# A change to a kernel

A Trainium2 kernel in Tile for eight cores. Each change is traced through the code before it is run; then its result is given, and at the end why.

## The inputs

From the reference program:

~~~python
kernel_name = 'mk_sandwich_d1_jaxref_r4_e4b3e1'
~~~

The reference program's inputs, by name, type and shape, before any split over the cores:

~~~text
L0_attn_x: bfloat16 [8, 512, 256]
L0_attn_W_qkv: bfloat16 [768, 256]
L0_attn_W_o: bfloat16 [256, 256]
L0_attn_W_LTM: bfloat16 [16, 16, 16]
L0_attn_V_gs: bfloat16 [16]
L0_attn_V_T0: bfloat16 [16]
L0_attn_beta_tau: bfloat16 [16]
L0_attn_beta_gm: bfloat16 [16]
L0_attn_C_ch: bfloat16 [16]
L0_attn_gamma: bfloat16 [16]
L0_attn_alpha_ppd: bfloat16 [1]
L0_attn_IC_threshold: bfloat16 [1]
L0_ffn_W_fc: bfloat16 [1024, 256]
L0_ffn_W_proj: bfloat16 [256, 1024]
~~~

## The kernel

This version passes the check below.

~~~python
import ml_dtypes
import numpy as np
from concourse import mybir
from concourse.replica_groups import CoreAddress, get_dma_mask_from_physical, logical_to_physical_core_id
F32, F16, BF16 = mybir.dt.float32, mybir.dt.float16, mybir.dt.bfloat16
ALU = mybir.AluOpType
ACT = mybir.ActivationFunctionType
EPS = 1e-5
SCALE = 256.0
def input_shard_spec():
    eight = ("core_a", "core_b", "hbm")
    return {"L0_attn_x": (eight, None, None), "L0_ffn_W_fc": (eight, None), "L0_ffn_W_proj": (None, eight)}
def _spike_thresholds(beta=0.9, threshold=1.0, steps=5):
    f = np.float32
    def count(y):
        mem, n = f(0), 0
        for _ in range(steps):
            reset = f(1.0) if mem - f(threshold) > 0 else f(0.0)
            mem = f(f(f(beta) * mem) + y) - f(reset * f(threshold))
            n += int(mem - f(threshold) > 0)
        return n
    res = []
    for k in range(1, steps + 1):
        lo, hi = f(0), f(4)
        while True:
            mid = f((np.float64(lo) + np.float64(hi)) / 2)
            if mid <= lo or mid >= hi:
                break
            if count(mid) >= k:
                hi = mid
            else:
                lo = mid
        res.append(float(lo))
    return res
def _constants():
    p = np.arange(128)
    eye = np.eye(128)
    blk = (p[:, None] // 16 == p[None, :] // 16).astype(np.float64)
    perm = np.zeros((128, 128))
    perm[p, (p % 16) * 8 + p // 16] = 1
    ind = (p[:, None] % 16 == np.arange(16)[None, :]).astype(np.float64)
    mh = (p[:, None] // 16 == np.arange(8)[None, :]).astype(np.float64)
    sel = np.zeros((128, 4, 128))
    for g in range(2):
        sel[g * 8 + p % 8, g, p] = 1
        sel[g * 8 + p // 16, 2 + g, p] = 1
    cb = np.concatenate([eye, eye - blk / 16, blk / 16, perm, ind, mh], 1)
    dl, h = np.meshgrid(np.arange(4), np.arange(8), indexing="ij")
    me = ((p[:, None, None] // 8 % 4 == dl) & (p[:, None, None] % 8 == h)).reshape(128, 32)
    ch = np.concatenate([eye, np.repeat(me, 16, axis=1), mh], 1)
    cen = (np.eye(256) - 1 / 256).reshape(2, 128, 256).transpose(1, 0, 2).reshape(128, 512)
    return (cb.astype(ml_dtypes.bfloat16), np.concatenate([sel[:16], -sel[:16]]).reshape(32, 512).astype(ml_dtypes.bfloat16),
            ch.astype(np.float16), cen.astype(ml_dtypes.bfloat16))
ORDER = """
sg t1 pb E00 E01 XEb0 prb t2 Vp1 thS kx0 g1 t3 c2 t4 c4 C00 rc3p wP wP E10 thE C01 k0 c1 XEb1 v1 rc5p rc2p rc0p c3 Kp1
U00p C10 U01v E11 Qp0 c5 XEa1 c6 cfA P00 C11 U10v E20 P01 rc1p C20 E30 U11v U20p q0 S0 P10 ks1 P11 C30 kv1 G0 E21 S1
C21 kl1 XBp E40 P20 U30v kx1 U21v Qp1 C40 k1 G1 q1 XR P30 E31 P21 K01p Y0 C31 E41 K00p Z01 U31v U40p S2 C41 z01 wop
E50 P31 G2 U41p R0 C50 Z00 r01 A01 R1 S3 U50p z00 rc4a r00 A00 P40 wc G3 rc6p rc7a P41 tf E60 wf E51 C60 wo C51 E70
K03p K02p C70 E61 S4 K11p R2 C61 U51p U70v P50 woc E71 G4 Z03 R3 z03 C71 r03 K12v U61p P51 U60v Z02 A03 S5 z02 P60 Z11
z11 r02 U71p P70 G5 A02 P61 y0 Z12 S6 z12 Y1 R5 wm K13p r11 FB K10p G6 Z13 A11 z13 P71 R4 wm S7 Z10 R6 wm wm z10 G7
r13 r10 R7 r12 A13 A12 A10 y1
"""
ORDER2 = """
T0 T1 s0 T2 s1 c0 warm s2 c1 i0 i2 c2 l0 l2 i1 m0 m2 l1 o2 x2 k2 n2 o0 x0 k0 T3 n0 d2 d0 s3 t2 m1 t0 f2a o1 c3 k1 F21
f0a x1 n1 i3 d1 F00 l3 r21 m3 x3 t1 r00 F01 f1v h21a h00w F11 r01 o3 Y00 h11v k3 h01a F10 n3 Y01 d3 r10 t3 F20 y0 h10p
f3v a0 Y11 r20 b0 F30 p0 Y10 B0 r30 h20p C0 y1 h30a F31 a1 q0 Y21 b1 p1 r31 Y20 B1 g0 h31w e0 C1 y2 M0 Y31 a2 q1 N0 b2
p2 Y30 g1 e1 B2 y3 M1 C2 a3 N1 q2 b3 p3 g2 e2 B3 M2 C3 N2 q3 g3 e3 M3 N3
"""
def kernel(tc, ins, outs):
    nc = tc.nc
    x_in, out = ins["L0_attn_x"], outs[0]
    theta = _spike_thresholds()
    cb_np, sel_np, ch_np, cen_np = _constants()
    cb_d = nc.inline_tensor(cb_np, name="const_bf")
    sel_d = nc.inline_tensor(sel_np, name="const_sel")
    ch_d = nc.inline_tensor(ch_np, name="const_fp")
    cen_d = nc.inline_tensor(cen_np, name="const_cen")
    v, s, pe, gp = nc.vector, nc.scalar, nc.tensor, nc.gpsimd
    E = mybir.EngineType
    with (
        tc.sbuf_pool(name="res", bufs=1) as res,
        tc.sbuf_pool(name="wk", bufs=3) as wk,
        tc.sbuf_pool(name="w2", bufs=2) as w2,
        tc.sbuf_pool(name="w4", bufs=4) as w4,
    ):
      with (
        tc.psum_pool(name="pev", bufs=2) as pev,
        tc.psum_pool(name="pp", bufs=2) as pp,
        tc.psum_pool(name="ps", bufs=1) as ps,
        tc.psum_pool(name="py", bufs=1) as py,
      ):
        s.preload_act_table_set("natural_log_exp_and_others")
        def T(shape, dt, name):
            return res.tile(shape, dt, name=name)
        def bank(name="sm", dt=F32, shape=None):
            pool = {"sm": ps, "P": pp, "y": py, "ev": pev}[name]
            return pool.tile([128] + list(shape or [512]), dt, name=name)
        def ev():
            return pev.tile([128, 2, 512], F32, name="ev")
        zz = T([128, 512], F16, "zz")
        v.memset(zz[:], 0.0)
        xb = T([128, 4, 256], BF16, "xb")
        xv = x_in[:, :, :].rearrange("o (c j) d -> c (o j) d", j=4)
        wqkv = T([128, 6, 256], BF16, "wqkv")
        wqv = ins["L0_attn_W_qkv"][:, :].rearrange("(b p) d -> p b d", p=128)
        cb = T([128, cb_np.shape[1]], BF16, "cb")
        selt = T([128, 512], BF16, "selt")
        ch = T([128, ch_np.shape[1]], F16, "ch")
        cen = T([128, 2, 256], BF16, "cen")
        wn = T([128, 2, 16], BF16, "wn")
        pd = T([128, 1], BF16, "pd")
        pr = [T([128, 2], BF16, "pr0"), T([16, 4], BF16, "pr1")]
        for t in (selt, pd, pr[0]):
            v.memset(t[:], 0.0)
        wo = T([128, 2, 256], BF16, "wo")
        wfl = T([128, 4, 128], BF16, "wfl")
        def param(eng, i):
            n = ["V_gs", "V_T0", "beta_tau", "C_ch", "beta_gm", "gamma", "alpha_ppd", "IC_threshold"][i]
            src = ins["L0_attn_" + n][:].rearrange("(h o) -> h o", o=1)
            dst = pd[i * 16 : i * 16 + 16] if i < 2 else pr[0][0:16, i - 2 : i - 1] if i < 4 else pr[1][:, i - 4 : i - 3]
            eng.dma_start(out=dst, in_=src if i < 6 else src.broadcast_to([16, 1]))
        nc.sync.dma_start(out=xb[:, 0:2], in_=xv[:, 0:2])
        s.dma_start(out=xb[:, 2:4], in_=xv[:, 2:4])
        gp.dma_start(out=wn[:], in_=ins["L0_attn_W_LTM"][:, :, :].rearrange("(g h) d e -> (h d) g e", g=2))
        nc.sync.dma_start(out=wqkv[:, 2:6], in_=wqv[:, 2:6])
        param(gp, 4)
        param(s, 0)
        nc.sync.dma_start(out=cb[:], in_=cb_d[:, :])
        param(gp, 5)
        param(s, 1)
        param(s, 2)
        param(s, 3)
        nc.sync.dma_start(out=selt[0:32], in_=sel_d[:, :])
        nc.sync.dma_start(out=ch[:], in_=ch_d[:, :])
        nc.sync.dma_start(out=wqkv[:, 0:2], in_=wqv[:, 0:2])
        param(nc.sync, 6)
        param(nc.sync, 7)
        nc.sync.dma_start(out=wfl[:, 0:2], in_=ins["L0_ffn_W_fc"][:, :].rearrange("p (b d) -> p b d", b=2))
        nc.sync.dma_start(out=wfl[:, 2:4], in_=ins["L0_ffn_W_proj"][:, :].rearrange("(b p) d -> p b d", p=128))
        nc.sync.dma_start(out=wo[:], in_=ins["L0_attn_W_o"][:, :].rearrange("(b p) d -> p b d", p=128))
        nc.sync.dma_start(out=cen[:], in_=cen_d[:, :].rearrange("p (k d) -> p k d", k=2))
        identb, mcen, j16, permc, ind, mhb = (
            cb[:, 0:128], cb[:, 128:256], cb[:, 256:384], cb[:, 384:512], cb[:, 512:528], cb[:, 528:536])
        sel = selt[:].rearrange("p (q m) -> p q m", q=4)
        identh, mexp, mhh = ch[:, 0:128], ch[:, 128:640], ch[:, 640:648]
        XR = T([128, 4, 2, 4, 4, 4, 8], F16, "XR")
        rd = T([128, 4, 2, 16], F16, "rd")
        rp = T([128, 5, 2, 16], F32, "rp")
        rc4 = [T([128, 4, 128], F32, f"rc4_{u}") for u in range(8)]
        every = [T([128, 7, 256], BF16, f"every{j}") for j in range(4)]
        mine = [T([128, 256], BF16, f"mine{j}") for j in range(4)]
        wfp = T([128, 4, 128], F16, "wfp")
        wfT8 = T([128, 8, 512], F16, "wfT8")
        cc_ctx = tc.collective(replica_groups=[list(range(8))], shared_outs=[e[:] for e in every] + [wfT8[:]], sems=5)
        cc = cc_ctx.__enter__()
        order = tc.manual_schedule(engines={E.PE, E.DVE, E.Activation, E.Pool})
        order.__enter__()
        bd = T([128, 2, 8, 16], BF16, "bd")
        for g in range(2):
            gp.tensor_tensor(
                bd[:, g], mhb.unsqueeze(2).broadcast_to([128, 8, 16]), wn[:, g].unsqueeze(1).broadcast_to([128, 8, 16]), op=ALU.mult)
        gp.memset(XR[:].rearrange("p j g q l m h -> p (j g q l m h)").bitcast(mybir.dt.uint32), 0)
        mh = T([128, 8], F32, "mh")
        gp.tensor_copy(mh[:], mhb)
        gp.memset(rp[:, 0], 1.0)
        for t in rc4:
            gp.memset(t[:, :, 0:1], 0.0)
        def rstd_of(var, name, n, eps=EPS, scale=1.0):
            t = w2.tile([128, n], F32, name="ln_" + name)
            s.activation(t[:], var, ACT.Ln, bias=eps, scale=scale)
            r = w2.tile([128, n], F32, name="rs_" + name)
            s.activation(r[:], t[:], ACT.Exp, scale=-0.5)
            return r
        def warm(n, name=None):
            w = bank(name) if name else ev()[:, 0]
            for _ in range(n):
                pe.matmul(w[:], zz[:, 0:128], zz[:], start=True, stop=True)
        warm(8)
        st1 = T([128, 4, 6], F32, "st1")
        mv1 = T([128, 4, 2], F32, "mv1")
        rs1 = [None, None]
        for h in range(2):
            for j in (2 * h, 2 * h + 1):
                v.bn_stats(st1[:, j, :], xb[:, j, :])
            for j in (2 * h, 2 * h + 1):
                v.bn_aggr(mv1[:, j, :], st1[:, j, :])
            rs1[h] = rstd_of(mv1[:, 2 * h : 2 * h + 2, 1], "l1", 2)
        wqT = T([128, 2, 256], F16, "wqT")
        wkT = T([128, 2, 256], F16, "wkT")
        wvT = T([128, 2, 2, 16, 8], F16, "wvT")
        tk = bank(shape=[2, 256])
        for kt in range(2):
            for g in range(2):
                pe.matmul(tk[:, kt, g * 128 : (g + 1) * 128], wqkv[:, 2 + g, kt * 128 : (kt + 1) * 128], mcen, start=True, stop=True)
        s.copy(wkT[:], tk[:])
        tv = bank("ev", BF16, [4, 128])
        for kt in range(2):
            for g in range(2):
                pe.transpose(tv[:, kt * 2 + g, :], wqkv[:, 4 + g, kt * 128 : (kt + 1) * 128], identb)
        def per_head(dst, t):
            for i in range(4):
                pe.matmul(dst[:, i // 2, (i % 2) * 8 : (i % 2) * 8 + 4], sel[0:16, i, :], t[:], start=True, stop=True)
        pv_ps = bank("y", shape=[96])
        pvs = T([128, 96], F32, "pvs")
        prm_ps = pev.tile([128, 4, 2], F32, name="ev")
        V4p = pv_ps[:, 0:64].rearrange("p (a e) -> p a e", a=4)
        for i in range(4):
            pe.matmul(V4p[:, i, :], sel[:, i, :], pd[:, 0:1].broadcast_to([128, 16]), start=True, stop=False)
            if i < 2:
                pe.matmul(V4p[:, i, :], permc, wn[:, i], start=False, stop=True)
            else:
                pe.matmul(V4p[:, i, :], bd[:, i % 2].rearrange("p h e -> p (h e)"), ind, start=False, stop=True)
                pe.matmul(pv_ps[:, 32 + i * 16 : 48 + i * 16], bd[:, i % 2].rearrange("p h e -> p (h e)"), ind, start=True, stop=True)
        xn = T([128, 4, 256], F16, "xn")
        xnT = T([128, 2, 4, 128], F16, "xnT")
        tps = []
        for h in range(2):
            tps.append(bank("P", F16, [2, 2, 128]))
            for j in (2 * h, 2 * h + 1):
                v.tensor_scalar(xn[:, j, :], xb[:, j, :], mv1[:, j, 0:1], rs1[h][:, j % 2 : j % 2 + 1], op0=ALU.subtract, op1=ALU.mult)
                for kt in range(2):
                    pe.transpose(tps[h][:, kt, j % 2, :], xn[:, j, kt * 128 : (kt + 1) * 128], identh)
        for i in range(4):
            pe.matmul(prm_ps[:, i, :], sel[:, i, :], pr[0][:], start=True, stop=True)
        warm(2, "sm")
        V4 = pvs[:, 0:64].rearrange("p (a e) -> p a e", a=4)
        pv2 = pvs[:, 64:96].rearrange("p (a e) -> p a e", a=2)
        ab = T([128, 4, 16], F32, "ab")
        s.activation(ab[:], V4p, ACT.Abs)
        v.tensor_copy(pvs[:], pv_ps[:])
        s.activation(ab[:], ab[:], ACT.Exp, scale=-1.0)
        v.tensor_copy(xnT[:, :, 0:2, :], tps[0][:])
        s.activation(ab[:], ab[:], ACT.Ln, bias=1.0)
        s.copy(wvT[:].rearrange("p k g d h -> p (k g) d h"), tv[:].rearrange("p k (h d) -> p k d h", h=8))
        nbt = T([128, 4, 1], F32, "nbt")
        rC = T([128, 4, 1], F32, "rC")
        tau = T([128, 2, 1], F32, "tau")
        v.reciprocal(rC[:], prm_ps[:, :, 1:2])
        v.tensor_copy(xnT[:, :, 2:4, :], tps[1][:])
        v.scalar_tensor_tensor(nbt[:], prm_ps[:, :, 0:1], -1.0, rC[:], op0=ALU.mult, op1=ALU.mult)
        XE = [[T([128, 3, n, 16], F16, f"XE{g}{i}") for i, n in enumerate((8, 24))] for g in range(2)]
        def build_xe(g, i):
            n = (8, 24)[i]
            m = slice(0, 8) if i == 0 else slice(8, 32)
            v.tensor_tensor(
                XE[g][i][:],
                mexp.rearrange("p (m e) -> p m e", e=16)[:, m].unsqueeze(1).broadcast_to([128, 3, n, 16]),
                rd[:, 0:3, g].unsqueeze(2).broadcast_to([128, 3, n, 16]),
                op=ALU.mult,
            )
        def r_power(w):
            s.activation(rp[:, w], lnr[:, 2:4], ACT.Exp, scale=float(w))
        def project(lhs, t):
            for kt in range(2):
                pe.matmul(t, lhs(kt), xnT[:, kt].rearrange("p j c -> p (j c)"), start=kt == 0, stop=kt == 1)
        q16 = [T([128, 512], F16, f"q16_{g}") for g in range(2)]
        k16 = [T([128, 512], F16, f"k16_{g}") for g in range(2)]
        v16 = [T([128, 512], F16, f"v16_{g}") for g in range(2)]
        ksq = [T([128, 512], BF16, f"ksq_{g}") for g in range(2)]
        kps = [None, None]
        def b16(ap):
            return ap.broadcast_to([128, 4, 16])
        def bb(i):
            return prb[:, :, i : i + 1].broadcast_to([128, 2, 16])
        wB = T([128, 2, 16], F16, "wB")
        XW = T([128, 2, 16, 8], F16, "XW")
        gp.tensor_scalar(wB[:], pv2, SCALE, None, op0=ALU.mult)
        gp.tensor_tensor(
            XW[:].rearrange("p g d h -> p (g d) h"), wB[:].rearrange("p g d -> p (g d)").unsqueeze(2).broadcast_to([128, 32, 8]),
            mhh.unsqueeze(1).broadcast_to([128, 32, 8]), op=ALU.mult)
        vp0 = bank("P")
        project(lambda kt: wvT[:, kt, 0].rearrange("p d h -> p (d h)"), vp0[:])
        kps[0] = bank("y")
        project(lambda kt: wkT[:, kt, 0:128], kps[0][:])
        tq = bank(dt=BF16, shape=[2, 256])
        for kt in range(2):
            for g in range(2):
                pe.transpose(tq[:, kt, g * 128 : (g + 1) * 128], wqkv[:, g, kt * 128 : (kt + 1) * 128], identb)
        sp = T([128, 4, 16], F32, "sp")
        v.scalar_tensor_tensor(sp[:], V4, 0.0, ab[:], op0=ALU.max, op1=ALU.add)
        v.tensor_copy(tau[:], prm_ps[:, 2:4, 0:1])
        lnr = T([128, 4, 16], F32, "lnr")
        v.tensor_tensor(lnr[:], sp[:], b16(nbt[:]), op=ALU.mult)
        for j in range(3):
            s.activation(rd[:, j], lnr[:, 0:2], ACT.Exp, scale=float(3 - j))
        s.activation(ksq[0][:], kps[0][:], ACT.Square)
        v.tensor_copy(v16[0][:], vp0[:])
        kl = [None, None]
        def k_var(g, name):
            kv = bank(name)
            pe.matmul(kv[:], j16, ksq[g][:], start=True, stop=True)
            return kv
        def k_ln(g, kv):
            kl[g] = w2.tile([128, 512], F32, name="kl")
            s.activation(kl[g][:], kv[:], ACT.Ln, bias=EPS)
        warm(3, "P")
        kv0 = k_var(0, "P")
        for w in (4, 1, 2, 3):
            r_power(w)
        k_ln(0, kv0)
        build_xe(0, 0)
        v.tensor_copy(wqT[:], tq[:])
        prb = T([128, 2, 4], F32, "prb")
        sg = T([128, 2, 16], F32, "sg")
        th = T([128, 2, 16], F32, "th")
        gb = T([128, 2, 1], F32, "gb")
        cf = T([128, 2, 16], F32, "cf")
        CR = T([128, 5, 2, 16], F16, "CR")
        XB = T([128, 4, 2, 16, 8], F16, "XB")
        woT = T([128, 2, 256], F16, "woT")
        y16 = [T([128, 512], F16, f"y16_{g}") for g in range(2)]
        bk, ves, Us, Ps, Gs, qks, z16s, r16s, Ss = ({} for _ in range(9))
        def copy_bank(dst, key):
            s.copy(dst, bk[key][:])
        def pb():
            bk["pb"] = bank(shape=[2, 16])
            per_head(bk["pb"], pr[1])
        def prb_copy():
            v.tensor_copy(prb[:], bk["pb"][:, 1].rearrange("p (b i) -> p b i", i=8)[:, :, 0:4])
        def sg_exp():
            s.activation(sg[:], sg[:], ACT.Exp)
        def th_exp():
            s.activation(th[:], th[:], ACT.Exp, scale=2.0)
        tiny = {
            "sg": lambda: v.tensor_tensor(sg[:], V4[:, 2:4], sp[:, 2:4], op=ALU.subtract),
            "t1": lambda: v.tensor_tensor(th[:], sp[:, 2:4], tau[:].broadcast_to([128, 2, 16]), op=ALU.mult),
            "t2": lambda: v.tensor_tensor(th[:], th[:], bb(3), op=ALU.subtract),
            "t3": lambda: v.tensor_tensor(th[:], th[:], bb(2), op=ALU.mult),
            "t4": lambda: v.tensor_single_scalar(th[:], th[:], 30.0, op=ALU.min),
            "g1": lambda: v.scalar_tensor_tensor(gb[:], prb[:, :, 0:1], SCALE, prb[:, :, 1:2], op0=ALU.mult, op1=ALU.mult),
            "c1": lambda: v.tensor_scalar_add(th[:], th[:], 1.0),
            "c2": lambda: v.tensor_tensor(cf[:], sp[:, 2:4], sg[:], op=ALU.mult),
            "c3": lambda: v.reciprocal(th[:], th[:]),
            "c4": lambda: v.tensor_tensor(cf[:], cf[:], gb[:].broadcast_to([128, 2, 16]), op=ALU.mult),
            "c5": lambda: v.tensor_scalar(th[:], th[:], -2.0, 1.0, op0=ALU.mult, op1=ALU.add),
            "c6": lambda: v.tensor_tensor(cf[:], cf[:], th[:], op=ALU.mult),
            "cfA": lambda: v.tensor_tensor(CR[:], rp[:], cf[:].unsqueeze(1).broadcast_to([128, 5, 2, 16]), op=ALU.mult),
        }
        def build_xr():
            v.tensor_tensor(
                XR[:].rearrange("p j g q l m h -> p (j g q) (l m) h")[:, :, 0:16:5, :],
                CR[:, 1:5].rearrange("p w g (q l) -> p (w g q) l", l=4).unsqueeze(3).broadcast_to([128, 32, 4, 8]),
                mhh.unsqueeze(1).unsqueeze(1).broadcast_to([128, 32, 4, 8]), op=ALU.mult)
        def build_xb(eng):
            dst = XB[:].rearrange("p l g d h -> p (l g d) h")
            src = CR[:, 0:4].rearrange("p l g d -> p (l g d)")
            if eng == "a":
                for h in range(8):
                    s.activation(dst[:, :, h], src, ACT.Copy, scale=mh[:, h : h + 1])
            else:
                (gp if eng == "p" else v).tensor_tensor(
                    dst, src.unsqueeze(2).broadcast_to([128, 128, 8]), mhh.unsqueeze(1).broadcast_to([128, 128, 8]), op=ALU.mult)
        def build_rc4(u, on_pool):
            g, dl = divmod(u, 4)
            src = rp[:, 4, g].rearrange("p (q l) -> p q l", l=4)[:, :, dl : dl + 1].broadcast_to([128, 4, 127])
            (gp.tensor_copy if on_pool else s.copy)(rc4[u][:, :, 1:128], src)
        def proj(key, name, lhs):
            bk[key] = bank(name)
            project(lhs, bk[key][:])
        def k_square(g):
            s.activation(ksq[g][:], bk["K", g][:], ACT.Square)
        def k_exp(g):
            s.activation(kl[g][:], kl[g][:], ACT.Exp, scale=-0.5)
        def k_norm(g):
            v.tensor_tensor(k16[g][:], bk["K", g][:], kl[g][:], op=ALU.mult)
        def expand(u, i):
            g, dl = divmod(u, 4)
            e = bk["E", u, i] = ev()
            w, m = (XE[g][0], 0) if dl == 0 else (XE[g][1], dl * 8 - 8)
            for j in range(4):
                for q in (2 * i, 2 * i + 1):
                    pe.matmul(
                        e[:, q % 2, j * 128 : (j + 1) * 128],
                        w[q * 32 : (q + 1) * 32, j, m : m + 8].rearrange("p h e -> p (h e)") if j < 3
                        else mexp[q * 32 : (q + 1) * 32, dl * 128 : (dl + 1) * 128],
                        v16[g][q * 32 : (q + 1) * 32, j * 128 : (j + 1) * 128],
                        start=True, stop=True)
        def expand_copy(u, i):
            ves[u, i] = wk.tile([128, 2, 512], F16, name="ve", bufs=6)
            s.copy(ves[u, i][:], bk["E", u, i][:])
        def outer(u, i, on_pool):
            Us[u, i] = wk.tile([128, 2, 512], F16, name="U", bufs=7)
            (gp if on_pool else v).tensor_tensor(
                Us[u, i][:], ves[u, i][:], k16[u // 4][:].unsqueeze(1).broadcast_to([128, 2, 512]), op=ALU.mult)
        def state_mm(u, i):
            if u not in Ps:
                Ps[u] = bank("P")
            seg = Ps[u][:, i * 256 : (i + 1) * 256].rearrange("p (q c) -> p q c", q=2)
            pe.matmul(seg[:, :, 0], identh, zz[:, 0:2], start=True, stop=True, skip_group_check=True)
            for j in range(4):
                pe.matmul(
                    seg[:, :, 1:128], identh, Us[u, i][:, :, j * 128 : j * 128 + 127], start=j == 0, stop=j == 3,
                    skip_group_check=True)
        def scan(u):
            Ss[u] = wk.tile([128, 512], F16, name="S")
            v.tensor_tensor_scan(Ss[u][:], rc4[u][:].rearrange("p q c -> p (q c)"), Ps[u][:], 0.0, op0=ALU.mult, op1=ALU.add)
        def query(u):
            Gs[u] = wk.tile([128, 4, 4, 128], F16, name="G", bufs=3)
            v.tensor_tensor(
                Gs[u][:], Ss[u][:].rearrange("p (q c) -> p q c", q=4).unsqueeze(2).broadcast_to([128, 4, 4, 128]),
                q16[u // 4][:].rearrange("p (j c) -> p j c", j=4).unsqueeze(1).broadcast_to([128, 4, 4, 128]), op=ALU.mult)
        def readout(u):
            g, dl = divmod(u, 4)
            for j in range(4):
                for q in range(4):
                    pe.matmul(
                        bk["Y", g][q * 32 : (q + 1) * 32, j * 128 : (j + 1) * 128],
                        XR[:, j, g, q, dl].rearrange("p m h -> p (m h)"),
                        Gs[u][:, q, j, :], start=False, stop=dl == 3, skip_group_check=True)
        def lag_qk(g, l, on_pool):
            n = (4 - l) * 128
            qks[g, l] = wk.tile([128, 512], F16, name="qk")
            (gp if on_pool else v).tensor_tensor(qks[g, l][:, 0:n], q16[g][:, l * 128 : 512], k16[g][:, 0:n], op=ALU.mult)
        def lag_z(g, l):
            n = (4 - l) * 128
            bk["Z", g, l] = bank()
            pe.matmul(bk["Z", g, l][:, 0:n], XB[:, l, g].rearrange("p d h -> p (d h)"), qks[g, l][:, 0:n], start=True, stop=True)
        def lag_copy(g, l):
            n = (4 - l) * 128
            z16s[g, l] = wk.tile([128, 512], F16, name="z16")
            s.copy(z16s[g, l][:, 0:n], bk["Z", g, l][:, 0:n])
        def lag_r(g, l):
            n = (4 - l) * 128
            r16s[g, l] = wk.tile([128, 512], F16, name="r16")
            v.tensor_tensor(r16s[g, l][:, 0:n], z16s[g, l][:, 0:n], v16[g][:, 0:n], op=ALU.mult)
        def lag_acc(g, l):
            pe.matmul(bk["Y", g][:, l * 128 : 512], identh, r16s[g, l][:, 0 : 512 - l * 128], start=False, stop=False, skip_group_check=True)
        def open_y(g):
            bk["Y", g] = bank("y")
            pe.matmul(bk["Y", g][:], XW[:, g].rearrange("p d h -> p (d h)"), q16[g][:], start=True, stop=False, skip_group_check=True)
        def close_y(g):
            for h in range(2):
                sl = slice(h * 256, (h + 1) * 256)
                s.activation(y16[g][:, sl], bk["Y", g][:, sl], ACT.Copy, scale=1.0 / SCALE)
        wop = T([128, 4, 16, 8], BF16, "wop")
        def wo_t():
            to = bk["wo"] = bank(shape=[2, 256])
            for g in range(2):
                for b in range(2):
                    pe.matmul(
                        to[:, g, :], wop[:, b * 2 + g].rearrange("p d h -> p (d h)"), cen[:, b, :],
                        start=b == 0, stop=b == 1)
        wfc = T([128, 2, 128], F16, "wfc")
        wsum = T([128, 1], F32, "wsum")
        def centre_rows():
            junk = w2.tile([128, 2, 128], F16, name="junk")
            s.activation(junk[:], wfl[:, 0:2], ACT.Copy, accum_out=wsum[:])
            s.activation(wsum[:], wsum[:], ACT.Copy, scale=-1.0 / 256)
            s.activation(wfc[:], wfl[:, 0:2], ACT.Identity, bias=wsum[:])
        def ffn_t():
            bk["tf"] = bank(shape=[4, 128])
            for b in range(4):
                if b < 2:
                    pe.matmul(bk["tf"][:, b, :], wfc[:, b, :], identh, start=True, stop=True)
                else:
                    pe.matmul(bk["tf"][:, b, :], wfl[:, b, :], identb, start=True, stop=True)
        def ffn_bcast():
            inc = cc.remote_dma_broadcast_einops(
                wfT8[:], wfp[:].rearrange("p b f -> p (b f)"), remote_sem=cc.sems[4], repeat="R p f -> S p R f")
            cc.wait_inc(cc.sems[4], inc, acquire=[wfT8[:]])
        bk["K", 0] = kps[0]
        pieces = {
            "pb": pb, "prb": prb_copy, "thS": sg_exp, "thE": th_exp, "XR": build_xr,
            "rp4": lambda: r_power(4), "rpE": lambda: [r_power(w) for w in (1, 2, 3)],
            "wop": lambda: s.copy(wop[:], wo[:].rearrange("p b (g h d) -> p (b g) d h", g=2, h=8)),
            "wo": wo_t, "woc": lambda: copy_bank(woT[:], "wo"), "wm": lambda: warm(2), "wP": lambda: warm(2, "P"), "wc": centre_rows, "tf": ffn_t, "wf": lambda: copy_bank(wfp[:], "tf"), "FB": ffn_bcast,
            "kv1": lambda: bk.__setitem__("kv", k_var(1, "sm")), "kl1": lambda: k_ln(1, bk["kv"]),
            "Kp1": lambda: proj(("K", 1), "y", lambda kt: wkT[:, kt, 128:256]),
            "Vp1": lambda: proj(("V", 1), "sm", lambda kt: wvT[:, kt, 1].rearrange("p d h -> p (d h)")),
            "v1": lambda: copy_bank(v16[1][:], ("V", 1)), "ks1": lambda: k_square(1),
        }
        pieces |= tiny | {f"XB{e}": lambda e=e: build_xb(e) for e in "pav"}
        for g in range(2):
            pieces |= {
                f"Qp{g}": lambda g=g: proj(("Q", g), "sm", lambda kt: wqT[:, kt, g * 128 : (g + 1) * 128]),
                f"q{g}": lambda g=g: copy_bank(q16[g][:], ("Q", g)), f"kx{g}": lambda g=g: k_exp(g), f"k{g}": lambda g=g: k_norm(g),
                f"XEa{g}": lambda g=g: build_xe(g, 0), f"XEb{g}": lambda g=g: build_xe(g, 1),
                f"Y{g}": lambda g=g: open_y(g), f"y{g}": lambda g=g: close_y(g)}
            for l in range(4):
                pieces |= {
                    f"K{g}{l}{e}": lambda g=g, l=l, e=e: lag_qk(g, l, e == "p") for e in "pv"} | {
                    f"{n}{g}{l}": lambda f=f, g=g, l=l: f(g, l)
                    for n, f in (("Z", lag_z), ("z", lag_copy), ("r", lag_r), ("A", lag_acc))}
        for u in range(8):
            pieces |= {f"{n}{u}": lambda f=f, u=u: f(u) for n, f in (("S", scan), ("G", query), ("R", readout))}
            pieces |= {f"rc{u}{e}": lambda u=u, e=e: build_rc4(u, e == "p") for e in "pa"}
            for i in range(2):
                pieces |= {f"{n}{u}{i}": lambda f=f, u=u, i=i: f(u, i) for n, f in (("E", expand), ("C", expand_copy), ("P", state_mm))}
                pieces |= {f"U{u}{i}{e}": lambda u=u, i=i, e=e: outer(u, i, e == "p") for e in "pv"}
        for name in ORDER.split():
            pieces[name]()
      with (
        tc.psum_pool(name="pa", bufs=4) as pa,
        tc.psum_pool(name="ph", bufs=2) as ph,
        tc.psum_pool(name="pb", bufs=2) as pb,
      ):
        w8 = wfT8[:].rearrange("p r (b f) -> p r b f", b=4)
        ops, xcs, x2s, tps, xfTs, hps, hrs, h16s, yps, yfs, cmps, accs, cnts = ({} for _ in range(13))
        def t4(shape, dt, name):
            return w4.tile([128] + shape, dt, name=name)
        def sumsq(src, dst):
            junk = w2.tile([128, 256], F16, name="junk")
            s.activation(junk[:], src, ACT.Square, scale=1.0 / 16, accum_out=dst)
        def rstd(name, src, j, eps=EPS):
            d = sc[name, j][:]
            return (lambda: s.activation(d, sc[src, j][:], ACT.Ln, bias=eps), lambda: s.activation(d, d, ACT.Exp, scale=-0.5))
        sc = {(n, j): T([128, 1], F32, f"{n}{j}") for n in ("soo", "sox", "rs", "rsb", "sc", "rsc") for j in range(4)}
        def warm2():
            w = ph.tile([128, 512], F32, name="ph")
            for _ in range(6):
                pe.matmul(w[:], zz[:, 0:128], zz[:], start=True, stop=True)
        def out_proj(j):
            ops[j] = pa.tile([128, 256], F32, name="pa")
            for g in range(2):
                pe.matmul(ops[j][:], y16[g][:, j * 128 : (j + 1) * 128], woT[:, g, :], start=g == 0, stop=g == 1)
        def cross(j):
            junk = w2.tile([128, 256], F16, name="junkv")
            v.scalar_tensor_tensor(junk[:], ops[j][:], 2.0 / 256, xb[:, j, :], op0=ALU.mult, op1=ALU.mult, accum_out=sc["sox", j][:])
        def var_a(j):
            v.scalar_tensor_tensor(
                sc["sox", j][:], sc["soo", j][:], sc["rs", j][:], sc["sox", j][:], op0=ALU.mult, op1=ALU.add)
        def var_b(j):
            v.scalar_tensor_tensor(
                sc["rsb", j][:], sc["sox", j][:], sc["rs", j][:], mv1[:, j, 1:2], op0=ALU.mult, op1=ALU.add)
        def resid(j):
            xcs[j] = t4([256], F16, "xc")
            v.scalar_tensor_tensor(xcs[j][:], ops[j][:], sc["rs", j][:], xb[:, j, :], op0=ALU.mult, op1=ALU.add)
        diags = {}
        def diag(j):
            diags[j] = t4([128], F16, "diag")
            v.tensor_scalar(diags[j][:], identh, sc["rsb", j][:], None, op0=ALU.mult)
        def transp(j):
            tps[j] = pb.tile([128, 2, 128], F32, name="pb")
            for kt in range(2):
                pe.matmul(tps[j][:, kt, :], xcs[j][:, kt * 128 : (kt + 1) * 128], diags[j][:], start=True, stop=True)
        def xft(j, on_act):
            xfTs[j] = t4([2, 128], F16, "xfT")
            (s.copy if on_act else v.tensor_copy)(xfTs[j][:], tps[j][:])
        def ffn1(j, h):
            hp = hps[j, h] = ph.tile([128, 4, 128], F32, name="ph")
            for f in range(4):
                for kt in range(2):
                    pe.matmul(hp[:, f, :], w8[:, 4 * h + f, kt, :], xfTs[j][:, kt, :], start=kt == 0, stop=kt == 1)
        def relu(j, h):
            hrs[j, h] = w4.tile([128, 4, 128], F16, name="hr")
            s.activation(hrs[j, h][:], hps[j, h][:], ACT.Relu)
        def square(j, h, how):
            h16s[j, h] = w4.tile([128, 4, 128], F16, name="h16", bufs=8)
            if how == "v":
                r = w4.tile([128, 4, 128], F16, name="hr")
                v.tensor_single_scalar(r[:], hps[j, h][:], 0.0, op=ALU.max)
                v.tensor_tensor(h16s[j, h][:], r[:], r[:], op=ALU.mult)
            elif how == "a":
                s.activation(h16s[j, h][:], hrs[j, h][:], ACT.Square)
            else:
                (gp if how == "p" else v).tensor_tensor(h16s[j, h][:], hrs[j, h][:], hrs[j, h][:], op=ALU.mult)
        def ffn2(j, h):
            first = j not in yps
            if first:
                yps[j] = pb.tile([128, 2, 128], F32, name="pb")
            for dk in range(2):
                for f in range(4):
                    pe.matmul(
                        yps[j][:, dk, :], w8[:, 4 * h + f, 2 + dk, :], h16s[j, h][:, f, :], start=first and dk == 0 and f == 0,
                        stop=not first and f == 3, skip_group_check=True)
        def yf(j):
            yfs[j] = t4([256], F16, "yf")
            s.copy(yfs[j][:], yps[j][:].rearrange("p k c -> p (k c)"))
        def spike(j, k):
            cmps[j, k] = w2.tile([128, 256], BF16, name=f"cmp{k}")
            v.tensor_single_scalar(cmps[j, k][:], yfs[j][:], theta[k], op=ALU.is_gt)
        def spikes_a(j):
            spike(j, 0)
            spike(j, 1)
        def sum_a(j):
            accs[j, 0] = t4([256], BF16, "acca")
            gp.tensor_tensor(accs[j, 0][:], cmps[j, 0][:], cmps[j, 1][:], op=ALU.add)
        def spikes_b(j):
            for k in (2, 3, 4):
                spike(j, k)
            a = accs[j, 1] = t4([256], BF16, "accb")
            v.tensor_tensor(a[:], cmps[j, 2][:], cmps[j, 3][:], op=ALU.add)
        def sum_b(j):
            a = accs[j, 1]
            v.tensor_tensor(a[:], a[:], cmps[j, 4][:], op=ALU.add)
        def count(j):
            cnts[j] = pa.tile([128, 256], F32, name="pa")
            for n in (1, 0):
                for dk in range(2):
                    pe.matmul(
                        cnts[j][:], accs[j, n][:, dk * 128 : (dk + 1) * 128], cen[:, dk, :], start=n == 1 and dk == 0,
                        stop=n == 0 and dk == 1)
        def final(j):
            v.scalar_tensor_tensor(mine[j][:], cnts[j][:], sc["rsc", j][:], xcs[j][:], op0=ALU.mult, op1=ALU.add)
        ov = out[:, :, :].rearrange("r (c j) d -> c j r d", j=4)
        def send(j):
            for arm in tc.SwitchCoreId([E.Pool, E.SP], n=128):
                rank = arm.logical % 8
                chip = [logical_to_physical_core_id(arm.logical - rank + r, arm // 128) for r in range(8)]
                masks = [get_dma_mask_from_physical(p, chip[0]) for p in chip]
                root = CoreAddress.from_physical(chip[0])
                if rank:
                    cc.remote_dma(
                        every[j][:, rank - 1, :], mine[j][:], remote_sem=cc.sems[j],
                        pid=root.pnc, routing_id=root.rid, dma_engine_mask=masks[rank])
                else:
                    cc.wait_inc(cc.sems[j], sum(m.bit_count() for m in masks[1:]), acquire=[every[j][:]])
                    nc.sync.dma_start(out=ov[:, j, 0], in_=mine[j][:])
                    nc.sync.dma_start(out=ov[:, j, 1:8], in_=every[j][:])
        pieces = {"warm": warm2}
        for j in range(4):
            pieces |= {
                f"{n}{j}": lambda f=f, j=j: f(j)
                for n, f in (
                    ("T", out_proj), ("c", cross), ("m", var_a), ("o", var_b), ("x", resid), ("d", diag), ("t", transp), ("y", yf),
                    ("a", spikes_a), ("p", sum_a), ("b", spikes_b), ("B", sum_b), ("C", count), ("M", final), ("N", send))}
            pieces |= {
                f"s{j}": lambda j=j: sumsq(ops[j][:], sc["soo", j][:]),
                f"q{j}": lambda j=j: sumsq(cnts[j][:], sc["sc", j][:]),
                f"f{j}a": lambda j=j: xft(j, True), f"f{j}v": lambda j=j: xft(j, False)}
            for h in range(2):
                pieces |= {f"{n}{j}{h}": lambda f=f, j=j, h=h: f(j, h) for n, f in (("F", ffn1), ("r", relu), ("Y", ffn2))}
                pieces |= {f"h{j}{h}{e}": lambda j=j, h=h, e=e: square(j, h, e) for e in "vwpa"}
            pieces[f"i{j}"], pieces[f"l{j}"] = rstd("rs", "soo", j)
            pieces[f"k{j}"], pieces[f"n{j}"] = rstd("rsb", "rsb", j)
            pieces[f"g{j}"], pieces[f"e{j}"] = rstd("rsc", "sc", j, 25.0 * EPS)
        for name in ORDER2.split():
            pieces[name]()
        order.__exit__(None, None, None)
        cc_ctx.__exit__(None, None, None)
~~~

## The check

Each version is built for the chip and then run in the instruction-level simulator with its race detector on. The run must end, and the outputs must be finite and agree with the reference within bounds. A version can fail by a data race, a semaphore race, a deadlock, NaN or inf, wrong values, a read of memory that it has not written, or a refusal by the build. The simulator fills memory that was never written with NaN and refuses most reads of bytes that still belong to an earlier tile. Tile gives a tile its slot at its first write; tiles of one tag take their slots in the order in which the code first writes them, while other ready work may be reordered; a deadlock over slots is found when the kernel is built.

## Change 1, to the kernel above

~~~diff
--- before.py
+++ after.py
@@ -55,9 +55,9 @@
 sg t1 pb E00 E01 XEb0 prb t2 Vp1 thS kx0 g1 t3 c2 t4 c4 C00 rc3p wP wP E10 thE C01 k0 c1 XEb1 v1 rc5p rc2p rc0p c3 Kp1
 U00p C10 U01v E11 Qp0 c5 XEa1 c6 cfA P00 C11 U10v E20 P01 rc1p C20 E30 U11v U20p q0 S0 P10 ks1 P11 C30 kv1 G0 E21 S1
 C21 kl1 XBp E40 P20 U30v kx1 U21v Qp1 C40 k1 G1 q1 XR P30 E31 P21 K01p Y0 C31 E41 K00p Z01 U31v U40p S2 C41 z01 wop
-E50 P31 G2 U41p R0 C50 Z00 r01 A01 R1 S3 U50p z00 rc4a r00 A00 P40 wc G3 rc6p rc7a P41 tf E60 wf E51 C60 wo C51 E70
-K03p K02p C70 E61 S4 K11p R2 C61 U51p U70v P50 woc E71 G4 Z03 R3 z03 C71 r03 K12v U61p P51 U60v Z02 A03 S5 z02 P60 Z11
-z11 r02 U71p P70 G5 A02 P61 y0 Z12 S6 z12 Y1 R5 wm K13p r11 FB K10p G6 Z13 A11 z13 P71 R4 wm S7 Z10 R6 wm wm z10 G7
+E50 P31 E51 G2 U41p C50 R0 Z00 r01 P40 E60 C51 rc4a U50p P41 S3 z00 A01 E70 C60 r00 R1 G3 U51p A00 S4 rc6p U60v P50
+C70 E61 R2 rc7a wc K03p K02p C61 tf wf E71 G4 U70v C71 wo U61p woc P51 R3 U71p S5 Z03 z03 r03 A03 K11p P60 Z02 z02 r02
+A02 y0 P70 P61 G5 S6 K12v Z11 z11 Z12 z12 Y1 R5 wm K13p r11 FB K10p G6 Z13 A11 z13 P71 R4 wm S7 Z10 R6 wm wm z10 G7
 r13 r10 R7 r12 A13 A12 A10 y1
 """
 ORDER2 = """
~~~

### Trace

1. The diff is one hunk, inside the string `ORDER`. Three lines are replaced, running from `E50 P31` to the pieces before `Y1 R5`. No function body, shape, dtype, engine or pool changes, and `ORDER2` is untouched. The affected tags are `ev` (2 slots), `P` (2), `sm` (1), `y` (1), `ve` (6), `U` (7), `S`, `G`, `qk`, `z16` and `r16` (3 each). Engine order on PE, DVE, ACT and Pool changes.

2. Is any piece lost or doubled? For u=4..7 the new lines hold E50 E51 E60 E70 E61 E71, C50 C51 C60 C70 C61 C71, U41 U50 U51 U60 U70 U61 U71, P31 P40 P41 P50 P51 P60 P70 P61, S3 to S6, G2 to G5 and R0 to R3. They also hold K03 K02 K11 K12, Z00 Z03 Z02 Z11 Z12 with their z pieces, r01 r00 r03 r02, A01 A00 A03 A02, rc4a rc6p rc7a, wc tf wf wo woc and y0. The old lines hold the same set with the same engine suffixes, so nothing is dropped.

3. `ev` slots, `bufs=2`. Allocation order is E31, E41, E50, E51, E60, E70, E61, E71. E50 takes E31's slot after C31. E51, now early, needs C41, which stands before `wop`. E60 needs C50, E70 needs C51, E61 needs C60 and E71 needs C70; each copy stands before the expand that needs it. The tail's first `wm` needs C61 and the second needs C71. Could E61 (row groups 2,3) meet E60 (row groups 0,1) in one bank? The slot is released only after C60 has read E60, so the row tiles are not in flight together. E50 and E51 hold different live tiles. This closes.

4. `ve`, `bufs=6`. The copies run C00 C01 C10 C11 C20 C30 C21 C40 C31 C41 C50 C51 C60 C70 C61 C71. The eleventh, C50, needs U20. C51 needs U30, C60 needs U21, C70 needs U40, C61 needs U31 and the last, C71, needs U41. U41p is in the first new line, well before C71.

5. `U`, `bufs=7`. U41 is the tenth and needs P10. U50 needs P11, U51 needs P20, U60 needs P30, U70 needs P21, U61 needs P31 and U71 needs P40. All stand earlier. Inputs: U50p follows C50, U51p follows C51, U60v follows C60, U70v follows C70, U61p follows C61 and U71p follows C71.

6. `P`, `bufs=2`, is freed by the scan. P40 needs S2 (earlier line), P50 needs S3, P60 needs S4 and P70 needs S5. The new text reads `S3` ... `S4 rc6p U60v P50` ... `P51 R3 U71p S5` ... `P60` ... `P70 P61 G5 S6`. P70 before P61 leaves banks 6 and 7 both live, which fits two slots, and S6 then reads a finished bank 6. Does the `start=True` of P70 clear bits of bank 6? It clears only its own bank; P61 restarts its own columns. This closes.

7. Scans and queries. S4 reads `rc4[4]`: `rc4a` is before it. S5 uses the early `rc5p`, S6 follows `rc6p`, and S7 follows `rc7a`. With three `S` slots, S3 needs G0, S4 needs G1, S5 needs G2, S6 needs G3 and S7 needs G4; all precede. With three `G` slots, G3 needs R0, G4 needs R1, G5 needs R2, and the tail's G6 and G7 need R3 and R5; all precede.

8. The single `sm` bank. The sequence is Z01 z01, Z00 z00, tf wf, wo woc, Z03 z03, Z02 z02, Z11 z11, Z12 z12, then Z13 z13 and Z10 z10. No other `sm` allocation falls between a writer and its reader. `wc` precedes `tf`, `wop` precedes `wo`, and `wf` precedes `FB`.

9. Lag tiles. For `qk`, K02 needs Z01, K11 needs Z00, K12v needs Z03, K13 needs Z02 and K10 needs Z11. For `z16`, z02 needs r01, z11 needs r00, z12 needs r03, z13 needs r02 and z10 needs r11. For `r16`, r02 needs A01, r11 needs A00, r13 needs A03, r10 needs A02 and r12 needs A11. Every one stands earlier.

10. The `y` bank. Y0 opens with `start=True`; R0 to R3 and A00 to A03 use `start=False`. The Trainium skill's PSUM page says such matmuls add where the bit is set, so their order could alter only rounding, and among themselves it is unchanged. All eight precede `y0`, and `Y1` follows it.

11. Every data dependency and slot release points backwards in the traced order, so no engine queue can form a cycle. Tile supplies the cross-engine waits. The riskiest new access is E51 placed ahead of C50; it is closed by C41 standing before `wop`. The forecast is a pass.

Verdict before the run: it passes the check (chance of passing: 95 in 100).

### Result

The version passed the check.

## Why change 1 passed

A near version deadlocked:

~~~text
concourse.bass_interp.DeadlockException: Deadlock detected!
Tile sm_815 (needed by I-816, InstMatmult from kernel.py::417) is waiting for a slot of tag 'sm' (without tag= or offset=, a tile's tag is its name) of pool 'ps' (bufs=1); all of that tag's slots are held by sm_783.
If the tiles on a line above must be live at the same time, raise bufs= for their tag or give some of them another tag.
Core 0, ins I-818, InstTensorCopy from kernel.py::421 deadlocked waiting for instruction I-816, InstMatmult from kernel.py::417 to complete in instruction I-818
[cut]
~~~

From that version to this one:

~~~diff
--- before.py
+++ after.py
@@ -57,5 +57,5 @@
 C21 kl1 XBp E40 P20 U30v kx1 U21v Qp1 C40 k1 G1 q1 XR P30 E31 P21 K01p Y0 C31 E41 K00p Z01 U31v U40p S2 C41 z01 wop
 E50 P31 E51 G2 U41p C50 R0 Z00 r01 P40 E60 C51 rc4a U50p P41 S3 z00 A01 E70 C60 r00 R1 G3 U51p A00 S4 rc6p U60v P50
-C70 E61 R2 rc7a wc K03p K02p C61 tf wf E71 G4 U70v C71 wo U61p P51 R3 U71p S5 Z03 z03 r03 A03 K11p P60 woc Z02 z02 r02
+C70 E61 R2 rc7a wc K03p K02p C61 tf wf E71 G4 U70v C71 wo U61p woc P51 R3 U71p S5 Z03 z03 r03 A03 K11p P60 Z02 z02 r02
 A02 y0 P70 P61 G5 S6 K12v Z11 z11 Z12 z12 Y1 R5 wm K13p r11 FB K10p G6 Z13 A11 z13 P71 R4 wm S7 Z10 R6 wm wm z10 G7
 r13 r10 R7 r12 A13 A12 A10 y1
~~~

The tightest place is the `sm` bank: pool `ps` has `bufs=1`, and `wo_t`, `ffn_t` and every `lag_z` draw from it. A tile can enter only after the reader of the previous one, and under `tc.manual_schedule` ACT takes its pieces in the order of `ORDER`. This version writes `wo U61p woc P51 R3 U71p S5 Z03 z03`, so `woc`, the copy that empties the `wo` tile into `woT`, precedes both `Z03` and ACT's `z03`.

The near version put `woc` after `P60`, behind `z03`. Then `Z03` waits for the slot held by the `wo` tile, that slot waits for `woc`, `woc` waits on ACT behind `z03`, and `z03` waits for `Z03`. The printed part of the message shows two of these links: sm_815, needed by InstMatmult I-816, waits for the slot held by sm_783, and copy I-818 waits for I-816. It names source lines, not pieces: counted in the printed kernel, line 417 is the matmul of `lag_z` and line 421 the copy of `lag_copy`. The near version differs only in where `woc` stands, and the first `sm` tile after `wo` is that of `Z03`, so sm_815 is `Z03`, sm_783 is `wo` and I-818 is `z03`. The deciding rule is the message's one-slot limit joined to the code's order. The kernel before the change was safe the same way: `woc E71 G4 Z03`. The other rings also release backwards: `ev`, `P`, `ve`, `U`, `S`, `G`, `qk`, `z16`, `r16`.

On a chip. No chip run of this version is shown, and a pass in the simulator leaves that open.

The trace in hindsight. The forecast was right. Step 8 decided it: it lists "wo woc, Z03 z03" and finds no other `sm` allocation between a writer and its reader, which is exactly the order the near version broke. Recounting the rings gives the same releases: C50 is the eleventh `ve` tile and needs U20, U41 the tenth `U` tile and needs P10, and `P50`, `P60`, `P70` need S3, S4, S5. One label is loose: step 2 opens with "For u=4..7", yet its list rightly includes P31, S3, G2, G3 and R0 to R3, which belong to lower u; the list itself is complete and nothing turns on the label. Step 11 ranked E51 before C50 as riskiest; that access is safe through `C41`, while the near run shows the one-slot `sm` bank breaking on a shift of `woc` alone. The pass settles the slot questions of steps 3 to 9 for the build. No step rested on left-out lines.

To carry over. When pieces of a manual schedule are reordered, check for each `bufs=1` tag that the copy emptying one tile stands before the next tile's first write, and before that next tile's own reader on the same engine.
